# A change to a kernel

A Trainium2 kernel in Tile for eight cores. Each change is traced through the code before it is run; then its result is given, and at the end why.

## The inputs

From the reference program:

~~~python
kernel_name = 'mk_adj_resnorm_d1_adj_r2_dffa20'
_drawn_inputs = setup_float32
def setup_float32(seed: int=0):
    np.random.seed(seed)
    _w = jnp.asarray
    def _rec_inputs():
        import jax
        import jax.numpy as jnp
        _gk = jax.random.key(0)
        x = -0.0002928 + 1 * jax.random.normal(jax.random.fold_in(_gk, 1), (8192, 128), jnp.float32)
        _w = (1.0 + jnp.arange(8192, dtype=jnp.float32)) ** (-0.5)
        _w = _w / _w.mean()
        _pij = jnp.clip(0.000976562 * _w[:, None] * _w[None, :], 0.0, 1.0)
        _a = jax.random.uniform(jax.random.fold_in(_gk, 2), (8192, 8192)) < _pij
        _a = jnp.logical_or(_a, jnp.eye(8192, dtype=bool))
        _af = _a.astype(jnp.float32)
        _af = _af * jax.random.uniform(jax.random.fold_in(_gk, 3), (8192, 8192), jnp.float32, 0.05, 6.10351e-05)
        adj = _af
        return (x, adj)
    x, adj = _rec_inputs()
    def _L0_gnn_setup():
        import jax, jax.numpy as jnp
        import numpy as np
        N_NODES = 8192
        D_FEAT = 128
        key = jax.random.key(0)
        k1, k2, k3, k4 = jax.random.split(key, 4)
        X = jax.random.normal(k1, (N_NODES, D_FEAT), dtype=jnp.float32)
        A_hat = jax.random.uniform(k2, (N_NODES, N_NODES), dtype=jnp.float32) / N_NODES
        w = jax.random.uniform(k3, (N_NODES,), dtype=jnp.float32)
        W_agg = jax.random.normal(k4, (D_FEAT, D_FEAT), dtype=jnp.float32) / np.sqrt(D_FEAT)
        return {'X': X, 'A_hat': A_hat, 'w': w, 'W_agg': W_agg}
    _L0_gnn_all = _L0_gnn_setup()
    _L0_gnn_in = {k: v for k, v in _L0_gnn_all.items() if k in ('w', 'W_agg')}
    del _L0_gnn_all
    return {'x': x, 'adj': adj, 'L0_gnn_w': _L0_gnn_in['w'], 'L0_gnn_W_agg': _L0_gnn_in['W_agg']}
def setup_float32(seed=0):
    import zlib
    import numpy as np
    out = dict(_drawn_inputs(seed))
    spreads = {}
    factors = {}
    for name, (base, spread) in spreads.items():
        noise = np.random.default_rng([zlib.crc32(name.encode()), seed]).standard_normal(out[name].shape)
        drawn = base * np.exp(spread * noise) if base else spread * noise
        out[name] = jnp.asarray(drawn.astype(out[name].dtype))
    for name, factor in factors.items():
        out[name] = (out[name] * factor).astype(out[name].dtype)
    return out
def setup_inputs():
    return {k: jnp.asarray(v).astype(jnp.bfloat16) for k, v in setup_float32(0).items()}
~~~

## The kernel

This version passes the check below.

~~~python
import concourse.bass as bass
import concourse.tile as tile
from concourse import mybir
from concourse.libnrt import (
    PhysicalAddress,
    get_dma_mask_from_physical,
    logical_to_physical_core_id,
)
FP32 = mybir.dt.float32
BF16 = mybir.dt.bfloat16
ALU = mybir.AluOpType
ACTF = mybir.ActivationFunctionType
ENG = mybir.EngineType
N_CORES = 8
N = 8192
D = 128
HALF = N // 2
PAIR_ROWS = 2048
EPS = 1e-5
class Chunk:
    def __init__(self, name, off, units, k):
        self.name, self.off, self.units, self.k = name, off, units, k
        self.n = sum(units)
        self.own, self.p = self.n // 2, self.n // 2 // k
class Direct:
    def __init__(self, name, off, units):
        self.name, self.off, self.units = name, off, units
        self.n = sum(units)
        self.k = self.n // 32
BIG = [Chunk(f"a{i}", 512 * i, (128,) * 4, 2) for i in range(3)]
SMALL = [Chunk("b", 1536, (128, 64, 64), 1), Chunk("c", 1792, (64, 64, 32), 1)]
SHARED = BIG + SMALL
DIRECT = [Direct("d0", 1952, (64,)), Direct("d1", 2016, (32,))]
D_OFF = DIRECT[0].off
D_ROWS = PAIR_ROWS - D_OFF
def input_shard_spec():
    return {"adj": (("core_a", "core_b"), "hbm")}
def route(arm, rank):
    lead = arm.logical - arm.logical % N_CORES
    target = logical_to_physical_core_id(lead + rank, arm.node_id_4, trn_type="TRN2")
    mask = get_dma_mask_from_physical(arm.pa.phys, target)
    return PhysicalAddress.from_phys(target), mask
def arrivals(arm, ranks):
    lead = arm.logical - arm.logical % N_CORES
    total = 0
    for r in ranks:
        src = logical_to_physical_core_id(lead + r, arm.node_id_4, trn_type="TRN2")
        total += get_dma_mask_from_physical(src, arm.pa.phys).bit_count()
    return total
def kernel(tc: tile.TileContext, ins: dict, outs: list) -> None:
    nc = tc.nc
    with (
        tc.sbuf_pool(name="const", bufs=1) as cpool,
        tc.sbuf_pool(name="araw", bufs=20) as apool,
        tc.sbuf_pool(name="work", bufs=3) as work,
        tc.sbuf_pool(name="tp", bufs=3) as tpool,
        tc.psum_pool(name="pagg", bufs=3) as pagg,
        tc.psum_pool(name="pout", bufs=2) as pout,
        tc.psum_pool(name="psig", bufs=1) as psig,
    ):
        part = {
            c.name: cpool.tile([128, c.own], BF16, name=f"part_{c.name}") for c in SHARED
        }
        recv = {
            c.name: cpool.tile([c.p, N_CORES, c.k, D], BF16, name=f"recv_{c.name}") for c in SHARED
        }
        for d in DIRECT:
            recv[d.name] = cpool.tile([128, 2, 4, d.n], BF16, name=f"recv_{d.name}")
            nc.vector.memset(recv[d.name][:], 0.0)
        shared = [t[:] for t in part.values()] + [t[:] for t in recv.values()]
        with (
            tc.collective(
                replica_groups=[list(range(N_CORES))],
                shared_outs=shared,
                sems=2 * len(SHARED) + len(DIRECT),
            ) as cc,
            tc.manual_schedule(
                engines={ENG.DVE, ENG.PE, ENG.Activation, ENG.SP, ENG.Pool}
            ),
        ):
            Body(tc, cc, ins, outs[0], part, recv, cpool, apool, work, tpool, pagg, pout, psig).run()
class Body:
    def __init__(self, tc, cc, ins, out, part, recv, cpool, apool, work, tpool, pagg, pout, psig):
        self.tc, self.nc, self.cc = tc, tc.nc, cc
        self.ins, self.out, self.part, self.recv = ins, out, part, recv
        self.cpool, self.apool, self.work, self.tpool = cpool, apool, work, tpool
        self.pagg, self.pout, self.psig = pagg, pout, psig
        names = [c.name for c in SHARED]
        self.xsem = {n: cc.sems[i] for i, n in enumerate(names)}
        gathered = names + [d.name for d in DIRECT]
        self.gsem = {n: cc.sems[len(names) + i] for i, n in enumerate(gathered)}
        self.hooks = []
        self.y, self.mv, self.rs, self.st, self.po_d = {}, {}, {}, {}, {}
    def setup(self):
        nc, cpool = self.nc, self.cpool
        x, w, wagg = self.ins["x"], self.ins["L0_gnn_w"], self.ins["L0_gnn_W_agg"]
        pid = nc.partition_id()
        h = pid & 1
        pair = nc.s_assert_within(pid >> 1, 0, 3)
        self.h, self.is0 = h, pid == 0
        self.x_sb = [cpool.tile([128, 16, D], BF16, name=f"x_sb{m}") for m in range(2)]
        x_half = x[bass.ds(h * HALF, HALF), :].rearrange("(q m r u) f -> m q r (u f)", q=4, m=2, r=32)
        for m in range(2):
            nc.scalar.dma_start(self.x_sb[m][:], x_half[m])
        w_row = cpool.tile([1, D_ROWS], BF16, name="w_row")
        nc.gpsimd.dma_start(
            w_row[:], w[bass.ds(pair * PAIR_ROWS + D_OFF, D_ROWS)].unsqueeze(0)
        )
        x2row = x[:, :].rearrange("(q k) f -> q (k f)", k=2)
        w2row = w[:].rearrange("(q k) -> q k", k=2)
        base2 = pair * (PAIR_ROWS // 2) + h
        base1 = pair * PAIR_ROWS + h
        nb, na = len(BIG), 128 * len(BIG)
        wo_a = cpool.tile([128, nb, 2], BF16, name="wo_a")
        xo_a = cpool.tile([128, nb, 2 * D], BF16, name="xo_a")
        wo, xo = {}, {}
        for i, c in enumerate(BIG):
            wo[c.name] = wo_a[:, i]
            xo[c.name] = xo_a[:, i].rearrange("p (k f) -> p k f", k=2)
        w_sb = self.w_sb = cpool.tile([D, D], BF16, name="w_sb")
        with nc.allow_non_contiguous_dma(reason="per-row scalars"):
            nc.gpsimd.dma_start(
                wo_a[:], w2row[bass.ds(base2, na, step=2)].rearrange("(s p) k -> p s k", s=nb)
            )
            for c in SMALL:
                t = wo[c.name] = cpool.tile([c.p, 1], BF16, name=f"wo_{c.name}")
                nc.gpsimd.dma_start(t[:], w[bass.ds(base1 + c.off, c.p, step=2)].unsqueeze(1))
            for d in DIRECT:
                t = wo[d.name] = cpool.tile([128, d.k], BF16, name=f"wo_{d.name}")
                nc.gpsimd.dma_start(
                    t[:], bass.AP(tensor=w, offset=d.off, ap=[[PAIR_ROWS, 4], [d.k, 32], [1, d.k]])
                )
        nc.gpsimd.dma_start(w_sb[:], wagg[:, :])
        nc.gpsimd.dma_start(
            xo_a[:], x2row[bass.ds(base2, na, step=2)].rearrange("(s p) c -> p s c", s=nb)
        )
        b, c = SMALL
        for ch in SMALL:
            xo[ch.name] = cpool.tile([ch.p, 1, D], BF16, name=f"xo_{ch.name}")
        nc.gpsimd.dma_start(xo[b.name][:, 0], x[bass.ds(base1 + b.off, b.p, step=2), :])
        self.late = [(xo[c.name][:, 0], x[bass.ds(base1 + c.off, c.p, step=2), :])]
        for d in DIRECT:
            t = xo[d.name] = cpool.tile([128, d.k, D], BF16, name=f"xo_{d.name}")
            rows = [[PAIR_ROWS * D, 4], [d.k * D, 32], [1, d.k * D]]
            self.late.append((t[:], bass.AP(tensor=x, offset=d.off * D, ap=rows)))
        eps_sb = self.eps_sb = cpool.tile([128, 1], FP32, name="eps_sb")
        nc.gpsimd.memset(eps_sb[:], EPS)
        ones = cpool.tile([1, 128], BF16, name="ones")
        nc.gpsimd.memset(ones[:], 1.0)
        self.sg, sn = {}, {}
        sg_a = cpool.tile([128, nb, 2], FP32, name="sg_a")
        sn_a = cpool.tile([128, nb, 2], FP32, name="sn_a")
        nc.scalar.activation(sg_a[:], wo_a[:], ACTF.Sigmoid)
        nc.scalar.activation(sn_a[:], wo_a[:], ACTF.Sigmoid, scale=-1.0)
        for i, c in enumerate(BIG):
            self.sg[c.name], sn[c.name] = sg_a[:, i], sn_a[:, i]
        for c in SMALL:
            t = self.sg[c.name] = cpool.tile([c.p, 1], FP32, name=f"sg_{c.name}")
            nc.scalar.activation(t[:], wo[c.name][:], ACTF.Sigmoid)
        for c in SMALL + DIRECT:
            p = c.p if c in SMALL else 128
            t = sn[c.name] = cpool.tile([p, c.k], FP32, name=f"sn_{c.name}")
            nc.scalar.activation(t[:], wo[c.name][:], ACTF.Sigmoid, scale=-1.0)
        pw = self.psig.tile([128, D_ROWS], FP32, name="pw")
        nc.tensor.matmul(pw[:], lhsT=ones[:], rhs=w_row[:], start=True, stop=True)
        self.s_bc = cpool.tile([128, D_ROWS], FP32, name="s_bc")
        nc.scalar.activation(self.s_bc[:], pw[:], ACTF.Sigmoid)
        warm = cpool.tile([128, 1], FP32, name="warm")
        nc.scalar.activation(warm[:], eps_sb[:], ACTF.Sqrt)
        self.x2, self.yo = {}, {}
        self.xo, self.sn = xo, sn
        self.zsum, self.xsum, self.squares, self.nm = {}, {}, {}, {}
        for c in BIG:
            for kind, store in (("zs", self.zsum), ("xs", self.xsum), ("sq", self.squares)):
                t = store[c.name] = cpool.tile([128, 2], FP32, name=f"{kind}_{c.name}")
                nc.gpsimd.memset(t[:], 0.0)
        for c in SHARED + DIRECT:
            p = 128 if c in DIRECT else c.p
            nc.gpsimd.tensor_scalar(sn[c.name][:], sn[c.name][:], 1.0, None, ALU.add)
            self.x2[c.name] = cpool.tile([p, c.k, D], FP32, name=f"x2_{c.name}")
            if c in DIRECT:
                self.yo[c.name] = cpool.tile([128, c.k, D], BF16, name=f"yo_{c.name}")
            else:
                self.yo[c.name] = self.recv[c.name][:, 0]
        for c in BIG + SMALL[:1]:
            self.keep(c)
    def keep(self, c):
        for j in range(c.k):
            self.nc.scalar.activation(
                self.x2[c.name][:, j], self.xo[c.name][:, j], ACTF.Identity,
                scale=self.sn[c.name][:, j : j + 1],
                accum_out=self.xsum[c.name][:, j : j + 1] if c in BIG else None,
            )
    def swap(self, c, agp):
        for arm in self.tc.SwitchCoreId([ENG.Pool], n=512):
            rank = arm.logical % N_CORES
            pa, mask = route(arm, rank ^ 1)
            self.cc.remote_dma(
                self.part[c.name][:], agp[:, 1 - rank % 2],
                remote_sem=self.xsem[c.name],
                pid=pa.pnc, routing_id=pa.rid, dma_engine_mask=mask,
            )
            self.cc.wait_inc(
                self.xsem[c.name], arrivals(arm, [rank ^ 1]), acquire=[self.part[c.name][:]]
            )
    def gather(self, *chunks):
        for arm in self.tc.SwitchCoreId([ENG.Pool], n=512):
            rank = arm.logical % N_CORES
            for c in chunks:
                dst, sem = self.recv[c.name], self.gsem[c.name]
                if rank == 0:
                    self.cc.wait_inc(sem, arrivals(arm, range(1, N_CORES)), acquire=[dst[:]])
                    continue
                pa, mask = route(arm, 0)
                if c in DIRECT:
                    slot, src = dst[:, rank % 2, rank // 2], dst[:, 0, 0]
                else:
                    slot, src = dst[:, rank], dst[:, 0]
                self.cc.remote_dma(
                    slot, src, remote_sem=sem,
                    pid=pa.pnc, routing_id=pa.rid, dma_engine_mask=mask,
                )
    def load(self, src, cols):
        raw = self.apool.tile([128, cols], BF16, name="raw", tag=f"raw{cols}",
                              bufs=6)
        self.nc.sync.dma_start(raw[:], src)
        return raw
    def group_src(self, row):
        return self.ins["adj"][row : row + 32, :].rearrange("c (q m) -> q c m", q=4)
    def transpose(self, dst, raw, ms):
        pairs = raw[:].bitcast(FP32).rearrange("p (m r b) -> p m b r", m=ms, r=32)
        flat = dst.rearrange("p t c e -> p (t c e)").bitcast(FP32)
        self.nc.vector.transpose(flat.rearrange("p (m b c) -> p m b c", m=ms, b=8), pairs)
    def unit(self, ps, off, n, pieces=1):
        nc, g = self.nc, n // 32
        nt, cols = 32 // pieces, 1024 // pieces
        for m in range(pieces):
            t_sb = self.tpool.tile([128, g, nt // 2, 32, 2], BF16, name="t_sb",
                                   tag=f"t{g}_{pieces}", bufs=5 if g == 4 else 3)
            for i in range(g):
                if self.early:
                    raw = self.early.pop(0)
                else:
                    src = self.group_src(off + 32 * i)
                    raw = self.load(src[:, :, m * cols : (m + 1) * cols], cols)
                self.transpose(t_sb[:, i], raw, 2 // pieces)
                self.groups += 1.0 / pieces
                self.run_hooks()
            for tt in range(nt):
                t = m * nt + tt
                nc.tensor.matmul(
                    ps, lhsT=self.x_sb[t // 16][:, t % 16],
                    rhs=t_sb[:, :, tt // 2, :, tt % 2],
                    start=(t == 0), stop=(t == 31),
                )
    def run_hooks(self):
        while self.hooks and self.hooks[0][0] <= self.groups:
            self.hooks.pop(0)[1]()
    def at(self, lag, fn):
        self.hooks.append((self.groups + lag, fn))
        self.hooks.sort(key=lambda e: e[0])
    def project(self, c, agp):
        nc, p = self.nc, c.p
        po = self.pout.tile([128, 2, D], FP32, name="po")
        for j in range(c.k):
            mine = agp[:, bass.ds(self.h, 1), :].rearrange("f o (p k) -> f (o k) p", k=c.k)[:, j]
            nc.tensor.matmul(po[:p, j], lhsT=mine, rhs=self.w_sb[:], start=True, stop=False)
            other = self.part[c.name][:].rearrange("f (p k) -> f k p", k=c.k)[:, j]
            nc.tensor.matmul(po[:p, j], lhsT=other, rhs=self.w_sb[:], start=False, stop=True)
        z = self.work.tile([128, 2, D], FP32, name="z")
        for j in range(c.k):
            nc.scalar.activation(
                z[:p, j], po[:p, j], ACTF.Relu, scale=self.sg[c.name][:, j : j + 1],
                accum_out=self.zsum[c.name][:, j : j + 1] if c in BIG else None,
            )
        self.y[c.name] = z
    def bn(self, name, p, j):
        if j == 0:
            self.st[name] = self.work.tile([128, 2, 6], FP32, name=f"st_{name}", bufs=1)
        self.nc.vector.bn_stats(self.st[name][:p, j], self.y[name][:p, j])
    def aggregate(self, name, p, k):
        nc = self.nc
        mv = self.mv[name] = self.work.tile([128, 2, 2], FP32, name=f"mv_{name}", bufs=1)
        rs = self.rs[name] = self.work.tile([128, 2], FP32, name=f"rs_{name}", bufs=1)
        for j in range(k):
            nc.vector.bn_aggr(mv[:p, j], self.st[name][:p, j])
        nc.scalar.activation(rs[:p, :k], mv[:p, :k, 1], ACTF.Sqrt, bias=self.eps_sb[:p])
    def big_add(self, c):
        nc, k = self.nc, c.k
        z = self.y[c.name]
        nc.gpsimd.tensor_tensor(z[:], z[:], self.x2[c.name][:], ALU.add)
        nm = self.nm[c.name] = self.work.tile([128, 2], FP32, name="nm")
        nc.gpsimd.tensor_tensor(nm[:], self.zsum[c.name][:], self.xsum[c.name][:], ALU.add)
        nc.gpsimd.tensor_scalar(nm[:], nm[:], -1.0 / D, None, ALU.mult)
    def big_var(self, c):
        nc, k = self.nc, c.k
        junk = self.work.tile([128, 2, D], BF16, name="junk")
        ss = self.squares[c.name]
        for j in range(k):
            nc.scalar.activation(
                junk[:, j], self.y[c.name][:, j], ACTF.Square,
                bias=self.nm[c.name][:, j : j + 1], accum_out=ss[:, j : j + 1],
            )
        nc.scalar.activation(ss[:], ss[:], ACTF.Sqrt, bias=self.eps_sb[:], scale=1.0 / D)
    def big_out(self, c):
        nc = self.nc
        nc.vector.reciprocal(self.squares[c.name][:], self.squares[c.name][:])
        for j in range(c.k):
            nc.gpsimd.tensor_scalar(
                self.yo[c.name][:, j], self.y[c.name][:, j], self.nm[c.name][:, j : j + 1],
                self.squares[c.name][:, j : j + 1], ALU.add, ALU.mult,
            )
        self.gather(c)
    def add(self, c):
        z = self.y[c.name]
        self.nc.vector.tensor_tensor(
            z[: c.p, : c.k], z[: c.p, : c.k], self.x2[c.name][:], ALU.add
        )
        self.bn(c.name, c.p, 0)
    def add_rest(self, c):
        for j in range(1, c.k):
            self.bn(c.name, c.p, j)
        self.aggregate(c.name, c.p, c.k)
    def invert(self, name, p, k):
        self.nc.vector.reciprocal(self.rs[name][:p, :k], self.rs[name][:p, :k])
    def normalise(self, c):
        nc, name, k = self.nc, c.name, c.k
        p = 128 if c in DIRECT else c.p
        mv, rs, y = self.mv[name], self.rs[name], self.y[name]
        nb = self.work.tile([128, 2], FP32, name=f"nb_{name}", bufs=1)
        self.invert(name, p, k)
        nc.vector.scalar_tensor_tensor(
            nb[:p, :k], mv[:p, :k, 0], -1.0, rs[:p, :k], ALU.mult, ALU.mult
        )
        for j in range(k):
            nc.scalar.activation(
                self.yo[name][:, j], y[:p, j], ACTF.Identity,
                bias=nb[:p, j : j + 1], scale=rs[:p, j : j + 1],
            )
    def send_out(self, c):
        self.normalise(c)
        self.gather(c)
    def shared_chunk(self, c, lags=()):
        agp = self.work.tile([128, 2, c.own], BF16, name="agp", tag=f"agp{c.n}", bufs=2)
        done = 0
        for n in c.units:
            ps = self.pagg.tile([128, 128], FP32, name="ps")
            self.unit(ps[:, :n], c.off + done, n)
            half = slice(done // 2, (done + n) // 2)
            evac = self.nc.scalar.copy(
                agp[:, :, half].rearrange("f h (p k) -> f p h k", k=c.k),
                ps[:, :n].rearrange("f (p h k) -> f p h k", h=2, k=c.k),
            )
            done += n
        self.swap(c, agp)
        steps = (
            lambda: self.project(c, agp), lambda: self.big_add(c),
            lambda: self.big_var(c), lambda: self.big_out(c),
        )
        for lag, fn in zip(lags, steps):
            self.at(lag, fn)
        return agp, evac
    def direct_chunk(self, d, pieces):
        ps = self.pagg.tile([128, 128], FP32, name="ps")
        done = 0
        for n in d.units:
            self.unit(ps[:, done : done + n], d.off + done, n, pieces)
            done += n
        return ps
    def direct_evac(self, d, ps):
        ag = self.recv[d.name][:, 0, 0]
        o = d.off - D_OFF
        self.nc.vector.tensor_tensor(ag, ps[:, : d.n], self.s_bc[:, o : o + d.n], ALU.mult)
    def direct_project(self, d):
        nc = self.nc
        po = self.pout.tile([128, d.k, D], FP32, name=f"po_{d.name}", bufs=1)
        for b in range(d.k):
            for hh in range(2):
                lhsT = self.recv[d.name][:, hh].rearrange("f q (i k) -> f k (q i)", k=d.k)[:, b]
                nc.tensor.matmul(
                    po[:, b], lhsT=lhsT, rhs=self.w_sb[:],
                    start=(hh == 0), stop=(hh == 1),
                )
        self.po_d[d.name] = po
    def direct_add(self, d):
        y = self.y[d.name] = self.work.tile([128, d.k, D], FP32, name=f"y_{d.name}", bufs=1)
        self.nc.vector.scalar_tensor_tensor(
            y[:], self.po_d[d.name][:], 0.0, self.x2[d.name][:], ALU.max, ALU.add
        )
    def direct_stats(self, d):
        for j in range(d.k):
            self.bn(d.name, 128, j)
        self.aggregate(d.name, 128, d.k)
    def direct_last(self, d):
        nc = self.nc
        mv, rs, y = self.mv[d.name], self.rs[d.name], self.y[d.name]
        self.invert(d.name, 128, d.k)
        for j in range(d.k):
            nc.vector.tensor_scalar(
                self.yo[d.name][:, j], y[:, j], mv[:, j, 0:1], rs[:, j : j + 1],
                ALU.subtract, ALU.mult,
            )
    def store_shared(self, c, queue, lo=0, hi=None):
        w, hi = 2 * c.k * D, hi or c.p
        dst = bass.AP(
            tensor=self.out, offset=c.off * D + lo * w,
            ap=[[w, hi - lo], [PAIR_ROWS * D, 4], [1, w]],
        )
        src = self.recv[c.name][lo:hi].rearrange("p (q h) k f -> p q (h k f)", h=2)
        return queue.dma_start(dst, src, cond=self.is0)
    def store_direct(self, d):
        dst = bass.AP(
            tensor=self.out, offset=d.off * D,
            ap=[[PAIR_ROWS * D, 4], [d.k * D, 32], [1, d.k * D]],
        )
        self.nc.sync.dma_start(
            dst, self.yo[d.name][:].rearrange("p k f -> p (k f)"), cond=self.is0
        )
    def run(self):
        self.groups = 0.0
        self.early = [self.load(self.group_src(32 * i), 1024) for i in range(4)]
        self.setup()
        a0, a1, a2 = BIG
        b, c = SMALL
        d0, d1 = DIRECT
        self.shared_chunk(a0, (10, 11, 12, 14))
        self.shared_chunk(a1, (10, 11, 12, 14))
        self.shared_chunk(a2, (7, 8, 9, 13))
        agp_b, _ = self.shared_chunk(b)
        self.at(6.4, lambda: self.project(b, agp_b))
        agp_c, evac_c = self.shared_chunk(c)
        ps0 = self.direct_chunk(d0, 2)
        ps1 = self.direct_chunk(d1, 2)
        for dst, src in self.late:
            self.nc.sync.dma_start(dst, src)
        self.keep(c)
        self.direct_evac(d0, ps0)
        self.add(b)
        self.add_rest(b)
        self.direct_evac(d1, ps1)
        self.project(c, agp_c)
        self.gather(d0, d1)
        self.direct_project(d0)
        self.direct_project(d1)
        self.normalise(b)
        self.keep(d0)
        self.keep(d1)
        self.add(c)
        self.add_rest(c)
        self.direct_add(d0)
        self.normalise(c)
        self.gather(b, c)
        self.direct_stats(d0)
        self.direct_add(d1)
        self.direct_stats(d1)
        self.direct_last(d1)
        self.normalise(d0)
        self.store_shared(a0, self.nc.sync, 0, 64)
        second = self.store_shared(a0, self.nc.sync, 64, 128)
        self.tc.add_manual_dep(
            second.ins, evac_c.ins.name,
            mybir.DependencyInfo(mybir.DependencyClass.Sync, mybir.DependencyReason.DATA),
            reason="stores after the last swap",
        )
        for ch in (a1, a2, b):
            self.store_shared(ch, self.nc.sync)
        self.store_shared(c, self.nc.scalar)
        self.store_direct(d1)
        self.store_direct(d0)
~~~

## The check

Each version is built for the chip and then run in the instruction-level simulator with its race detector on. The run must end, and the outputs must be finite and agree with the reference within bounds. A version can fail by a data race, a semaphore race, a deadlock, NaN or inf, wrong values, a read of memory that it has not written, or a refusal by the build. The simulator fills memory that was never written with NaN and refuses most reads of bytes that still belong to an earlier tile. Tile gives a tile its slot at its first write; tiles of one tag take their slots in the order in which the code first writes them, while other ready work may be reordered; a deadlock over slots is found when the kernel is built. The race detector takes semaphore waits and drains, with what follows from them, as order. Queue order serves between TensorE's matmuls and transposes, except in the row-tile case below; on another engine it does not order a compute instruction's write after an earlier compute instruction's read, whatever the distance. It also counts as data races, when nothing orders them, two engines on one PSUM bank and 32-partition quadrant, reads included; two matmuls from different row tiles of one tiling mode into one bank and quadrant; and two Pool instructions in which different Q7 cores both read or both write the same 16 partitions, the cores being counted from each operand's start partition. A wait on an engine's compute instruction covers its earlier compute instructions. Most reads of SBUF or PSUM bytes last written under another tensor's name are refused, padding included.

## Change 1, to the kernel above

~~~diff
--- before.py
+++ after.py
@@ -30,9 +30,7 @@
 BIG = [Chunk(f"a{i}", 512 * i, (128,) * 4, 2) for i in range(3)]
 SMALL = [Chunk("b", 1536, (128, 64, 64), 1), Chunk("c", 1792, (64, 64, 32), 1)]
 SHARED = BIG + SMALL
-DIRECT = [Direct("d0", 1952, (64,)), Direct("d1", 2016, (32,))]
-D_OFF = DIRECT[0].off
-D_ROWS = PAIR_ROWS - D_OFF
+DIRECT = Direct("d", 1952, (64, 32))
 def input_shard_spec():
     return {"adj": (("core_a", "core_b"), "hbm")}
 def route(arm, rank):
@@ -64,15 +62,15 @@
         recv = {
             c.name: cpool.tile([c.p, N_CORES, c.k, D], BF16, name=f"recv_{c.name}") for c in SHARED
         }
-        for d in DIRECT:
-            recv[d.name] = cpool.tile([128, 2, 4, d.n], BF16, name=f"recv_{d.name}")
-            nc.vector.memset(recv[d.name][:], 0.0)
+        d = DIRECT
+        recv[d.name] = cpool.tile([128, 2, 4, d.n], BF16, name=f"recv_{d.name}")
+        nc.vector.memset(recv[d.name][:], 0.0)
         shared = [t[:] for t in part.values()] + [t[:] for t in recv.values()]
         with (
             tc.collective(
                 replica_groups=[list(range(N_CORES))],
                 shared_outs=shared,
-                sems=2 * len(SHARED) + len(DIRECT),
+                sems=2 * len(SHARED) + 1,
             ) as cc,
             tc.manual_schedule(
                 engines={ENG.DVE, ENG.PE, ENG.Activation, ENG.SP, ENG.Pool}
@@ -87,10 +85,10 @@
         self.pagg, self.pout, self.psig = pagg, pout, psig
         names = [c.name for c in SHARED]
         self.xsem = {n: cc.sems[i] for i, n in enumerate(names)}
-        gathered = names + [d.name for d in DIRECT]
+        gathered = names + [DIRECT.name]
         self.gsem = {n: cc.sems[len(names) + i] for i, n in enumerate(gathered)}
         self.hooks = []
-        self.y, self.mv, self.rs, self.st, self.po_d = {}, {}, {}, {}, {}
+        self.y, self.mv, self.rs, self.st = {}, {}, {}, {}
     def setup(self):
         nc, cpool = self.nc, self.cpool
         x, w, wagg = self.ins["x"], self.ins["L0_gnn_w"], self.ins["L0_gnn_W_agg"]
@@ -102,34 +100,23 @@
         x_half = x[bass.ds(h * HALF, HALF), :].rearrange("(q m r u) f -> m q r (u f)", q=4, m=2, r=32)
         for m in range(2):
             nc.scalar.dma_start(self.x_sb[m][:], x_half[m])
-        w_row = cpool.tile([1, D_ROWS], BF16, name="w_row")
-        nc.gpsimd.dma_start(
-            w_row[:], w[bass.ds(pair * PAIR_ROWS + D_OFF, D_ROWS)].unsqueeze(0)
-        )
+        w_row = cpool.tile([1, PAIR_ROWS], BF16, name="w_row")
+        nc.gpsimd.dma_start(w_row[:], w[bass.ds(pair * PAIR_ROWS, PAIR_ROWS)].unsqueeze(0))
         x2row = x[:, :].rearrange("(q k) f -> q (k f)", k=2)
-        w2row = w[:].rearrange("(q k) -> q k", k=2)
         base2 = pair * (PAIR_ROWS // 2) + h
         base1 = pair * PAIR_ROWS + h
         nb, na = len(BIG), 128 * len(BIG)
-        wo_a = cpool.tile([128, nb, 2], BF16, name="wo_a")
         xo_a = cpool.tile([128, nb, 2 * D], BF16, name="xo_a")
-        wo, xo = {}, {}
+        xo = {}
         for i, c in enumerate(BIG):
-            wo[c.name] = wo_a[:, i]
             xo[c.name] = xo_a[:, i].rearrange("p (k f) -> p k f", k=2)
         w_sb = self.w_sb = cpool.tile([D, D], BF16, name="w_sb")
+        d = DIRECT
+        wo_d = cpool.tile([128, d.k], BF16, name="wo_d")
         with nc.allow_non_contiguous_dma(reason="per-row scalars"):
             nc.gpsimd.dma_start(
-                wo_a[:], w2row[bass.ds(base2, na, step=2)].rearrange("(s p) k -> p s k", s=nb)
-            )
-            for c in SMALL:
-                t = wo[c.name] = cpool.tile([c.p, 1], BF16, name=f"wo_{c.name}")
-                nc.gpsimd.dma_start(t[:], w[bass.ds(base1 + c.off, c.p, step=2)].unsqueeze(1))
-            for d in DIRECT:
-                t = wo[d.name] = cpool.tile([128, d.k], BF16, name=f"wo_{d.name}")
-                nc.gpsimd.dma_start(
-                    t[:], bass.AP(tensor=w, offset=d.off, ap=[[PAIR_ROWS, 4], [d.k, 32], [1, d.k]])
-                )
+                wo_d[:], bass.AP(tensor=w, offset=d.off, ap=[[PAIR_ROWS, 4], [d.k, 32], [1, d.k]])
+            )
         nc.gpsimd.dma_start(w_sb[:], wagg[:, :])
         nc.gpsimd.dma_start(
             xo_a[:], x2row[bass.ds(base2, na, step=2)].rearrange("(s p) c -> p s c", s=nb)
@@ -139,32 +126,43 @@
             xo[ch.name] = cpool.tile([ch.p, 1, D], BF16, name=f"xo_{ch.name}")
         nc.gpsimd.dma_start(xo[b.name][:, 0], x[bass.ds(base1 + b.off, b.p, step=2), :])
         self.late = [(xo[c.name][:, 0], x[bass.ds(base1 + c.off, c.p, step=2), :])]
-        for d in DIRECT:
-            t = xo[d.name] = cpool.tile([128, d.k, D], BF16, name=f"xo_{d.name}")
-            rows = [[PAIR_ROWS * D, 4], [d.k * D, 32], [1, d.k * D]]
-            self.late.append((t[:], bass.AP(tensor=x, offset=d.off * D, ap=rows)))
+        t = xo[d.name] = cpool.tile([128, d.k, D], BF16, name="xo_d")
+        rows = [[PAIR_ROWS * D, 4], [d.k * D, 32], [1, d.k * D]]
+        self.late.append((t[:], bass.AP(tensor=x, offset=d.off * D, ap=rows)))
         eps_sb = self.eps_sb = cpool.tile([128, 1], FP32, name="eps_sb")
         nc.gpsimd.memset(eps_sb[:], EPS)
         ones = cpool.tile([1, 128], BF16, name="ones")
         nc.gpsimd.memset(ones[:], 1.0)
+        cols = 2 * nb + len(SMALL)
+        pw = self.psig.tile([128, cols + d.n], FP32, name="pw")
+        wide = w_row[:, : 512 * nb].rearrange("o (s p h j) -> o s p h j", p=128, h=2, j=2)
+        slices = [wide[:, i, :, bass.ds(h, 1), j] for i in range(nb) for j in range(2)]
+        for ch in SMALL:
+            t = w_row[:, ch.off : ch.off + 256].rearrange("o (p h) -> o p h", h=2)
+            slices.append(t[:, :, bass.ds(h, 1)])
+        for i, lhsT in enumerate(slices):
+            nc.tensor.matmul(
+                pw[:, i : i + 1], lhsT=lhsT.rearrange("o p h -> o (p h)"), rhs=ones[:, :1],
+                start=True, stop=True,
+            )
+        nc.tensor.matmul(
+            pw[:, cols:], lhsT=ones[:], rhs=w_row[:, d.off : d.off + d.n], start=True, stop=True
+        )
         self.sg, sn = {}, {}
-        sg_a = cpool.tile([128, nb, 2], FP32, name="sg_a")
-        sn_a = cpool.tile([128, nb, 2], FP32, name="sn_a")
-        nc.scalar.activation(sg_a[:], wo_a[:], ACTF.Sigmoid)
-        nc.scalar.activation(sn_a[:], wo_a[:], ACTF.Sigmoid, scale=-1.0)
-        for i, c in enumerate(BIG):
-            self.sg[c.name], sn[c.name] = sg_a[:, i], sn_a[:, i]
-        for c in SMALL:
-            t = self.sg[c.name] = cpool.tile([c.p, 1], FP32, name=f"sg_{c.name}")
-            nc.scalar.activation(t[:], wo[c.name][:], ACTF.Sigmoid)
-        for c in SMALL + DIRECT:
-            p = c.p if c in SMALL else 128
-            t = sn[c.name] = cpool.tile([p, c.k], FP32, name=f"sn_{c.name}")
-            nc.scalar.activation(t[:], wo[c.name][:], ACTF.Sigmoid, scale=-1.0)
-        pw = self.psig.tile([128, D_ROWS], FP32, name="pw")
-        nc.tensor.matmul(pw[:], lhsT=ones[:], rhs=w_row[:], start=True, stop=True)
-        self.s_bc = cpool.tile([128, D_ROWS], FP32, name="s_bc")
-        nc.scalar.activation(self.s_bc[:], pw[:], ACTF.Sigmoid)
+        sg_a = cpool.tile([128, cols], FP32, name="sg_a")
+        sn_a = cpool.tile([128, cols + d.k], FP32, name="sn_a")
+        nc.scalar.activation(sg_a[:], pw[:, :cols], ACTF.Sigmoid)
+        nc.scalar.activation(sn_a[:, :cols], pw[:, :cols], ACTF.Sigmoid, scale=-1.0)
+        nc.scalar.activation(sn_a[:, cols:], wo_d[:], ACTF.Sigmoid, scale=-1.0)
+        self.s_bc = cpool.tile([128, d.n], FP32, name="s_bc")
+        nc.scalar.activation(self.s_bc[:], pw[:, cols:], ACTF.Sigmoid)
+        nc.gpsimd.tensor_scalar(sn_a[:], sn_a[:], 1.0, None, ALU.add)
+        at = 0
+        for ch in SHARED:
+            self.sg[ch.name] = sg_a[: ch.p, at : at + ch.k]
+            sn[ch.name] = sn_a[: ch.p, at : at + ch.k]
+            at += ch.k
+        sn[d.name] = sn_a[:, cols:]
         warm = cpool.tile([128, 1], FP32, name="warm")
         nc.scalar.activation(warm[:], eps_sb[:], ACTF.Sqrt)
         self.x2, self.yo = {}, {}
@@ -174,14 +172,11 @@
             for kind, store in (("zs", self.zsum), ("xs", self.xsum), ("sq", self.squares)):
                 t = store[c.name] = cpool.tile([128, 2], FP32, name=f"{kind}_{c.name}")
                 nc.gpsimd.memset(t[:], 0.0)
-        for c in SHARED + DIRECT:
-            p = 128 if c in DIRECT else c.p
-            nc.gpsimd.tensor_scalar(sn[c.name][:], sn[c.name][:], 1.0, None, ALU.add)
-            self.x2[c.name] = cpool.tile([p, c.k, D], FP32, name=f"x2_{c.name}")
-            if c in DIRECT:
-                self.yo[c.name] = cpool.tile([128, c.k, D], BF16, name=f"yo_{c.name}")
-            else:
-                self.yo[c.name] = self.recv[c.name][:, 0]
+        for c in SHARED:
+            self.x2[c.name] = cpool.tile([c.p, c.k, D], FP32, name=f"x2_{c.name}")
+            self.yo[c.name] = self.recv[c.name][:, 0]
+        self.x2[d.name] = cpool.tile([128, d.k, D], FP32, name="x2_d")
+        self.yo[d.name] = cpool.tile([128, d.k, D], BF16, name="yo_d")
         for c in BIG + SMALL[:1]:
             self.keep(c)
     def keep(self, c):
@@ -191,28 +186,26 @@
                 scale=self.sn[c.name][:, j : j + 1],
                 accum_out=self.xsum[c.name][:, j : j + 1] if c in BIG else None,
             )
-    def swap(self, c, agp):
+    def exchange(self, swaps, gathers):
         for arm in self.tc.SwitchCoreId([ENG.Pool], n=512):
             rank = arm.logical % N_CORES
             pa, mask = route(arm, rank ^ 1)
-            self.cc.remote_dma(
-                self.part[c.name][:], agp[:, 1 - rank % 2],
-                remote_sem=self.xsem[c.name],
-                pid=pa.pnc, routing_id=pa.rid, dma_engine_mask=mask,
-            )
-            self.cc.wait_inc(
-                self.xsem[c.name], arrivals(arm, [rank ^ 1]), acquire=[self.part[c.name][:]]
-            )
-    def gather(self, *chunks):
-        for arm in self.tc.SwitchCoreId([ENG.Pool], n=512):
-            rank = arm.logical % N_CORES
-            for c in chunks:
+            for c, agp in swaps:
+                self.cc.remote_dma(
+                    self.part[c.name][:], agp[:, 1 - rank % 2],
+                    remote_sem=self.xsem[c.name],
+                    pid=pa.pnc, routing_id=pa.rid, dma_engine_mask=mask,
+                )
+                self.cc.wait_inc(
+                    self.xsem[c.name], arrivals(arm, [rank ^ 1]), acquire=[self.part[c.name][:]]
+                )
+            pa, mask = route(arm, 0) if rank else (None, None)
+            for c in gathers:
                 dst, sem = self.recv[c.name], self.gsem[c.name]
                 if rank == 0:
                     self.cc.wait_inc(sem, arrivals(arm, range(1, N_CORES)), acquire=[dst[:]])
                     continue
-                pa, mask = route(arm, 0)
-                if c in DIRECT:
+                if c is DIRECT:
                     slot, src = dst[:, rank % 2, rank // 2], dst[:, 0, 0]
                 else:
                     slot, src = dst[:, rank], dst[:, 0]
@@ -310,7 +303,8 @@
                 self.yo[c.name][:, j], self.y[c.name][:, j], self.nm[c.name][:, j : j + 1],
                 self.squares[c.name][:, j : j + 1], ALU.add, ALU.mult,
             )
-        self.gather(c)
+        if c is not BIG[-1]:
+            self.exchange([], [c])
     def add(self, c):
         z = self.y[c.name]
         self.nc.vector.tensor_tensor(
@@ -325,7 +319,7 @@
         self.nc.vector.reciprocal(self.rs[name][:p, :k], self.rs[name][:p, :k])
     def normalise(self, c):
         nc, name, k = self.nc, c.name, c.k
-        p = 128 if c in DIRECT else c.p
+        p = c.p
         mv, rs, y = self.mv[name], self.rs[name], self.y[name]
         nb = self.work.tile([128, 2], FP32, name=f"nb_{name}", bufs=1)
         self.invert(name, p, k)
@@ -337,22 +331,27 @@
                 self.yo[name][:, j], y[:p, j], ACTF.Identity,
                 bias=nb[:p, j : j + 1], scale=rs[:p, j : j + 1],
             )
-    def send_out(self, c):
-        self.normalise(c)
-        self.gather(c)
-    def shared_chunk(self, c, lags=()):
+    def normalise_fast(self, c):
+        mv, rs, p = self.mv[c.name], self.rs[c.name], c.p
+        self.invert(c.name, p, c.k)
+        for j in range(c.k):
+            self.nc.vector.tensor_scalar(
+                self.yo[c.name][:, j], self.y[c.name][:p, j], mv[:p, j, 0:1], rs[:p, j : j + 1],
+                ALU.subtract, ALU.mult,
+            )
+    def shared_chunk(self, c, lags=(), pieces=(), gathers=()):
         agp = self.work.tile([128, 2, c.own], BF16, name="agp", tag=f"agp{c.n}", bufs=2)
         done = 0
-        for n in c.units:
+        for i, n in enumerate(c.units):
             ps = self.pagg.tile([128, 128], FP32, name="ps")
-            self.unit(ps[:, :n], c.off + done, n)
+            self.unit(ps[:, :n], c.off + done, n, pieces[i] if pieces else 1)
             half = slice(done // 2, (done + n) // 2)
             evac = self.nc.scalar.copy(
                 agp[:, :, half].rearrange("f h (p k) -> f p h k", k=c.k),
                 ps[:, :n].rearrange("f (p h k) -> f p h k", h=2, k=c.k),
             )
             done += n
-        self.swap(c, agp)
+        self.exchange([(c, agp)], gathers)
         steps = (
             lambda: self.project(c, agp), lambda: self.big_add(c),
             lambda: self.big_var(c), lambda: self.big_out(c),
@@ -368,38 +367,44 @@
             done += n
         return ps
     def direct_evac(self, d, ps):
-        ag = self.recv[d.name][:, 0, 0]
-        o = d.off - D_OFF
-        self.nc.vector.tensor_tensor(ag, ps[:, : d.n], self.s_bc[:, o : o + d.n], ALU.mult)
+        self.nc.vector.tensor_tensor(
+            self.recv[d.name][:, 0, 0], ps[:, : d.n], self.s_bc[:], ALU.mult
+        )
     def direct_project(self, d):
-        nc = self.nc
-        po = self.pout.tile([128, d.k, D], FP32, name=f"po_{d.name}", bufs=1)
+        po = self.po_d = self.pout.tile([128, d.k, D], FP32, name="po_d", bufs=1)
         for b in range(d.k):
             for hh in range(2):
                 lhsT = self.recv[d.name][:, hh].rearrange("f q (i k) -> f k (q i)", k=d.k)[:, b]
-                nc.tensor.matmul(
-                    po[:, b], lhsT=lhsT, rhs=self.w_sb[:],
-                    start=(hh == 0), stop=(hh == 1),
+                self.nc.tensor.matmul(
+                    po[:, b], lhsT=lhsT, rhs=self.w_sb[:], start=(hh == 0), stop=(hh == 1)
                 )
-        self.po_d[d.name] = po
-    def direct_add(self, d):
-        y = self.y[d.name] = self.work.tile([128, d.k, D], FP32, name=f"y_{d.name}", bufs=1)
-        self.nc.vector.scalar_tensor_tensor(
-            y[:], self.po_d[d.name][:], 0.0, self.x2[d.name][:], ALU.max, ALU.add
-        )
-    def direct_stats(self, d):
-        for j in range(d.k):
-            self.bn(d.name, 128, j)
-        self.aggregate(d.name, 128, d.k)
-    def direct_last(self, d):
-        nc = self.nc
-        mv, rs, y = self.mv[d.name], self.rs[d.name], self.y[d.name]
-        self.invert(d.name, 128, d.k)
-        for j in range(d.k):
+    def direct_finish(self, d):
+        nc, k = self.nc, d.k
+        y = self.work.tile([128, k, D], FP32, name="y_d", bufs=1)
+        st = self.work.tile([128, k, 6], FP32, name="st_d", bufs=1)
+        mv = self.work.tile([128, k, 2], FP32, name="mv_d", bufs=1)
+        rs = self.work.tile([128, k], FP32, name="rs_d", bufs=1)
+        nb = self.work.tile([128, 1], FP32, name="nb_d", bufs=1)
+        for lo, hi in ((0, 2), (2, k)):
+            nc.vector.scalar_tensor_tensor(
+                y[:, lo:hi], self.po_d[:, lo:hi], 0.0, self.x2[d.name][:, lo:hi],
+                ALU.max, ALU.add,
+            )
+        for j in range(k):
+            nc.vector.bn_stats(st[:, j], y[:, j])
+        for j in range(k):
+            nc.vector.bn_aggr(mv[:, j], st[:, j])
+        nc.scalar.activation(rs[:], mv[:, :, 1], ACTF.Sqrt, bias=self.eps_sb[:])
+        nc.vector.reciprocal(rs[:], rs[:])
+        nc.vector.scalar_tensor_tensor(nb[:], mv[:, 0, 0:1], -1.0, rs[:, 0:1], ALU.mult, ALU.mult)
+        for j in range(1, k):
             nc.vector.tensor_scalar(
                 self.yo[d.name][:, j], y[:, j], mv[:, j, 0:1], rs[:, j : j + 1],
                 ALU.subtract, ALU.mult,
             )
+        nc.scalar.activation(
+            self.yo[d.name][:, 0], y[:, 0], ACTF.Identity, bias=nb[:], scale=rs[:, 0:1]
+        )
     def store_shared(self, c, queue, lo=0, hi=None):
         w, hi = 2 * c.k * D, hi or c.p
         dst = bass.AP(
@@ -408,12 +413,12 @@
         )
         src = self.recv[c.name][lo:hi].rearrange("p (q h) k f -> p q (h k f)", h=2)
         return queue.dma_start(dst, src, cond=self.is0)
-    def store_direct(self, d):
+    def store_direct(self, d, queue):
         dst = bass.AP(
             tensor=self.out, offset=d.off * D,
             ap=[[PAIR_ROWS * D, 4], [d.k * D, 32], [1, d.k * D]],
         )
-        self.nc.sync.dma_start(
+        queue.dma_start(
             dst, self.yo[d.name][:].rearrange("p k f -> p (k f)"), cond=self.is0
         )
     def run(self):
@@ -422,39 +427,30 @@
         self.setup()
         a0, a1, a2 = BIG
         b, c = SMALL
-        d0, d1 = DIRECT
+        d = DIRECT
         self.shared_chunk(a0, (10, 11, 12, 14))
         self.shared_chunk(a1, (10, 11, 12, 14))
-        self.shared_chunk(a2, (7, 8, 9, 13))
+        self.shared_chunk(a2, (7, 8, 9, 12))
         agp_b, _ = self.shared_chunk(b)
-        self.at(6.4, lambda: self.project(b, agp_b))
-        agp_c, evac_c = self.shared_chunk(c)
-        ps0 = self.direct_chunk(d0, 2)
-        ps1 = self.direct_chunk(d1, 2)
+        self.at(5.9, lambda: self.project(b, agp_b))
+        agp_c, evac_c = self.shared_chunk(c, pieces=(1, 2, 2), gathers=(a2,))
+        ps = self.direct_chunk(d, 2)
         for dst, src in self.late:
             self.nc.sync.dma_start(dst, src)
         self.keep(c)
-        self.direct_evac(d0, ps0)
+        self.keep(d)
         self.add(b)
+        self.direct_evac(d, ps)
         self.add_rest(b)
-        self.direct_evac(d1, ps1)
         self.project(c, agp_c)
-        self.gather(d0, d1)
-        self.direct_project(d0)
-        self.direct_project(d1)
         self.normalise(b)
-        self.keep(d0)
-        self.keep(d1)
         self.add(c)
         self.add_rest(c)
-        self.direct_add(d0)
-        self.normalise(c)
-        self.gather(b, c)
-        self.direct_stats(d0)
-        self.direct_add(d1)
-        self.direct_stats(d1)
-        self.direct_last(d1)
-        self.normalise(d0)
+        self.normalise_fast(c)
+        self.exchange([], [d, b])
+        self.direct_project(d)
+        self.exchange([], [c])
+        self.direct_finish(d)
         self.store_shared(a0, self.nc.sync, 0, 64)
         second = self.store_shared(a0, self.nc.sync, 64, 128)
         self.tc.add_manual_dep(
@@ -462,8 +458,6 @@
             mybir.DependencyInfo(mybir.DependencyClass.Sync, mybir.DependencyReason.DATA),
             reason="stores after the last swap",
         )
-        for ch in (a1, a2, b):
+        for ch in (a1, a2, b, c):
             self.store_shared(ch, self.nc.sync)
-        self.store_shared(c, self.nc.scalar)
-        self.store_direct(d1)
-        self.store_direct(d0)
+        self.store_direct(d, self.nc.scalar)
~~~

### Trace

1. Hunks in order.
 - `DIRECT` becomes one object, 96 rows at offset 1952, `k` = 3; `D_OFF` and `D_ROWS` go.
 - `kernel()`: one `recv_d` [128, 2, 4, 96], one memset, `sems=2 * len(SHARED) + 1`.
 - `__init__`: `gathered` names.
 - `setup`: `w_row` grows to 2048; `wo_a` and the SMALL `wo` loads go; `wo_d` [128, 3]; new matmuls into `pw` (bank of `psig`); `sg_a`, `sn_a`, `s_bc`; one Pool add; `x2_d`, `yo_d`.
 - `swap` and `gather` merge into `exchange`; `big_out` skips the gather for a2.
 - `normalise_fast` is new; `shared_chunk` gets `pieces` and `gathers`.
 - `direct_evac`, `direct_project`, `direct_finish` serve one `d`; `po_d` in `pout`.
 - `run`: lags, order, and the queues of the last stores.

2. Names and semaphores. `names` holds a0, a1, a2, b, c; `gathered` adds `d`. Indices run 0..4 for `xsem` and 5..10 for `gsem`, 11 in all; `2 * 5 + 1` = 11. Uses of the removed names: `self.gather`, `send_out`, `direct_add`, `direct_last`, `D_OFF`, `c in DIRECT` no longer occur. `self.po_d` is now an attribute set in `direct_project` before `direct_finish` reads it.

3. Weight columns. `cols = 2*3 + 2` = 8, and `pw` is [128, 104] FP32, 416 bytes, inside one bank. `wide[:, i, :, bass.ds(h, 1), j]` has row offset 512i + 4p + 2h + j. Chunk a keeps k = 2, so owner half h of partition p holds rows 512i + 2(2p + h) + j. The removed load took row pair `base2` + 2(128i + p), again 4p + 2h + j. They agree for i=0 p=0, i=1 p=64, i=2 p=127 (1024 + 508 + 2h + j, at most 1535).

4. SMALL columns. For b, offset 1536 + 2p + h; the old AP was `base1 + c.off` with step 2: equal. For c, the slice 1792..2047 yields 128 columns where c owns only 80; `sg_a[: ch.p, ...]` takes partitions 0..79. The surplus is real w data, finite, and unused. The slice ends exactly at 2048.

5. Is the stationary view legal? `lhsT.rearrange("o p h -> o (p h)")` merges a count of 1 at the end; the stride of a size-one dimension does not matter, so the result is [1, 128] with one step of 4 or 2 elements. `project` already joins a size-one `ds` dimension in `"f o (p k) -> f (o k) p"` and feeds it to the PE with a register offset, although there the unit dimension leads. How the builder treats a trailing one is not printed; a small build risk remains. Moving operand `ones[:, :1]` is [1, 1], written by the Pool memset just above. Output [128, 1] fp32 matches M = 128, N = 1.

6. Nine matmuls share one bank, each `start=True`. Could a later start spoil an earlier column? The Trainium skill's PSUM page states that the starting matmul clears only written-bits over bank and quadrants, not data. Each column is a single matmul with no later accumulation, so values survive. All ScalarE reads of `pw` come after in program order, with Tile's waits between the engines.

7. `sg_a`, `sn_a`. Two activations fill `sn_a`: columns 0..7 from `pw`, 8..10 from `wo_d`; then one Pool `tensor_scalar` adds 1.0 to all 11. The old code added 1.0 per chunk: the same value 1 + sigmoid(-w). `at` ends at 2+2+2+1+1 = 8, so `sn[d.name] = sn_a[:, cols:]` has 3 columns, matching `d.k`. `keep` reads [p, 1] scalars after the add. `s_bc` [128, 96] comes from `pw[:, 8:104]`, rows 1952..2047 of the pair.

8. Hooks against the a2 gather. Groups stand at 48 after a2, 56 after b. a2's hooks lie at 55, 56, 57, 60. In c the pieces are (1, 2, 2): 57, 58, then 58.5, 59, 59.5, 60, then 60.5, 61. The comparison is `<=`, halves are exact, so `big_out(a2)` is issued at 60, ahead of the exchange written after 61. Thus `recv[a2][:, 0]` has its writers before the send. `project(b)` is set at 61.9 and fires at 62, inside d (61.5, 62, ..., 64). b's swap was issued at 56. No hook is left over at 64.

9. `exchange` for c. Rank 3: route to 2, send `agp[:, 0]`, wait on `xsem[c]`, then `route(arm, 0)`, send slot `dst[:, 3]` of a2. Rank 0: route to 1, send, wait, then `(None, None)`, wait on `gsem[a2]`, `continue`. `pa` is reassigned only after the swap loop. Could rank 0 and others block each other? Every rank sends its c half before it waits, and no rank waits on rank 0 after its swap. a2's own data comes from Pool, DVE and ACT work issued earlier on each queue. No cycle forms.

10. Ending exchanges. `[d, b]`: sources are `recv[d][:, 0, 0]` (DVE `direct_evac`) and `recv[b][:, 0]` (ACT `normalise`), both issued before. `direct_project` then reads `recv_d`: on rank 0 after the acquire, elsewhere memset zeros plus its own slot. `[c]` takes the DVE output of `normalise_fast`, also issued before. Each `gsem` is waited on once, so no wait meets another's increments. Remote writes land in slots 1..7, or for d in [rank%2, rank//2], disjoint from rank 0's own.

11. d arithmetic. Units 64 and 32 land in `ps[:, 0:64]` and `ps[:, 64:96]` of one bank; the second unit's start follows the first's last matmul, and both use the full K = 128. `"f q (i k) -> f k (q i)"` with k=3: steps 96 and 3, 32·3 = 96, mergeable to 128 columns. Partition 32q + i, index b is row 2048q + 1952 + 3i + b, the same as `wo_d`, `xo_d` and the store AP.

12. `po_d` [128, 3, 128] is 1536 bytes, one bank. Banks: pagg 3, po 2, po_d 1, pw 1: 7 of 8. Groups b = 0, 1, 2 close one before the next starts. `direct_finish` takes one PSUM input per VectorE operation, reads `x2_d` written by `keep(d)`, and spans [0:2], [2:3] cover k = 3. Statistics: `mv[:, :, 1]` [128, 3] into `rs` [128, 3]; `nb` = -mean·rs for column 0, used by ScalarE; columns 1, 2 by VectorE. All `yo_d` columns get a writer before `store_direct`.

13. Tags. c's last units move to `t2_2` and `t1_2`, three slots each; their readers are matmuls in PE order, so slots free in turn. `z` uses three slots: a0, a1, a2, b (a0's), c (a1's); a0 and a1 finished by group 46 at the latest. `normalise_fast(c)` reads `mv`, `rs` made by `aggregate`. `w_row` grows by about 4 KiB, and SBUF stays far from the limit.

14. Stores. a2's store waits on its merged exchange; c's moves to the sync queue after b; d's goes to scalar after ScalarE writes column 0. Each has Tile's dependency on `recv` or `yo_d`. `evac_c` is still the last copy of chunk c.

15. Weighing. No fault was found on any schedule. The riskiest new access is the strided, register-offset weight view as stationary operand; the indices agree with the removed loads and the closest existing line is `lhsT=mine` in `project`. The second is the a2 send, closed by the hook at exactly 60. The forecast is a pass, with a remaining chance of a build refusal on the view.

Verdict before the run: it passes the check (chance of passing: 83 in 100).

### Result

The version passed the check.

## Why change 1 passed

A near version failed with a data race:

~~~text
concourse.bass_interp.WorkerRaceCondition: Worker process crashed during simulation: 1 (exit code 1)
Worker 1 raised bass_rust.RaceCondition: Multi-core race on recv_d_125: prior op issued by core 6, current op issued by core 0 (detected on core 0)
READ(recv_d_125) without proper synchronization with prior op WRITE(recv_d_125) that updates collective_10_88 to 16, but this READ only waited on collective_10_88 >= 0.
[cut]
~~~

From that version to this one:

~~~diff
--- before.py
+++ after.py
@@ -447,7 +447,7 @@
         self.add(c)
         self.add_rest(c)
-        self.direct_project(d)
         self.normalise_fast(c)
         self.exchange([], [d, b])
+        self.direct_project(d)
         self.exchange([], [c])
         self.direct_finish(d)
~~~

The easiest place to break is core 0's read of `recv_d` in `direct_project`. Its `lhsT=self.recv[d.name][:, hh]...` covers slots that the other cores fill by remote DMA. By default `wait_inc` executes nothing itself: it declares a coming count, and reads and writes of the `acquire=` buffer issued later on that core wait for it. Position in the code therefore decides.

Here `self.exchange([], [d, b])` stands before `self.direct_project(d)`. Rank 0's arm runs `self.cc.wait_inc(sem, arrivals(arm, range(1, N_CORES)), acquire=[dst[:]])` with `dst` being `recv_d`, so the matmuls that follow wait for the senders' counts.

In the near version `self.direct_project(d)` comes before the exchange. No count has yet been declared on `recv_d`, and the read carries no wait. The message says this: core 0's READ "only waited on collective_10_88 >= 0", while core 6's WRITE updates that semaphore to 16. The message does not name the reading instruction, but on core 0 no line other than the `direct_project` matmuls reads `recv_d`, and that is the call that moved. The threshold of 0 in the message fits a read issued before any count was declared.

On a chip. No chip run of this version is shown, and a pass in the simulator leaves that open.

The trace in hindsight. Step 10 decided it: "`direct_project` then reads `recv_d`: on rank 0 after the acquire". It has the order right, but step 15 ranks other places as riskiest and never returns to this one. Step 9 treats `wait_inc` as blocking: "Every rank sends its c half before it waits". It executes nothing by default and holds no engine; later accesses of the acquired buffer wait. Step 13's "a0 and a1 finished by group 46 at the latest" recounts correctly: a1 ends at 32, and its last lag is 14. The pass settles step 5's open doubt, a guess about the builder's treatment of the trailing unit dimension.

To carry over. When a change moves a read of a remotely written buffer, or the exchange that acquires it, check that the `wait_inc` naming that buffer in `acquire=` is issued before the read on the receiving core.
